# A change to a kernel

A Trainium2 kernel in raw Bass. Each change is traced through the code before it is run; then its result is given, and at the end why.

## The inputs

From the reference program:

~~~python
kernel_name = 'mk_audio_tower_d1_tok_audfeat512_r4_428c8b'
~~~

The reference program's inputs, by name, type and shape:

~~~text
x: float32 [16, 512, 128]
L0_tok_W0: float32 [128, 1024]
L0_tok_b0: float32 [128]
L0_tok_pos0: float32 [1, 127, 128]
L0_tok_W1: float32 [128, 2048]
L0_tok_b1: float32 [128]
L0_tok_pos1: float32 [1, 63, 128]
L0_tok_W2: float32 [128, 4096]
L0_tok_b2: float32 [128]
L0_tok_pos2: float32 [1, 31, 128]
L0_tok_scale_emb: float32 [3, 128]
L0_attn_w_qkv: float32 [384, 128]
L0_attn_w_agg: float32 [128, 128]
L0_attn_b_agg: float32 [128]
L0_ffn_expert_weights: float32 [1024, 2]
L0_ffn_expert_indices: int32 [1024, 2]
L0_ffn_w1: float32 [8, 128, 512]
L0_ffn_w2: float32 [8, 512, 128]
~~~

## The kernel

This version passes the check below. Parts that the changes do not touch are left out, as marked.

~~~python
from contextlib import ExitStack
import concourse.bass as bass
from concourse import mybir
F32 = mybir.dt.float32
F32R = mybir.dt.float32r
I32 = mybir.dt.int32
U32 = mybir.dt.uint32
ALU = mybir.AluOpType
ACT = mybir.ActivationFunctionType
AX_X = mybir.AxisListType.X
P = 128
BATCH, CTX = 16, 512
PATCHES = (8, 16, 32)
N_SCALE = tuple((CTX - p) // (p // 2) + 1 for p in PATCHES)
N_AT = (0, N_SCALE[0], N_SCALE[0] + N_SCALE[1])
N = sum(N_SCALE)
N0 = 104
N1 = N - N0
TILE_N = (N0, N1)
NE = N + 1
NB = -(-N // 32)
TAPS = sum(PATCHES)
TAP_AT = (0, PATCHES[0], PATCHES[0] + PATCHES[1])
GROUP = 8
GROUPS = BATCH // GROUP
HEADS, DH = 8, 16
HALF = HEADS // 2
EPS = 1e-5
PHASES = 4
T_FFN, TOP_K, EXPERTS, FFN = 1024, 2, 8, 512
FC = FFN // P
N_TILES = T_FFN * TOP_K // P + EXPERTS - 1
FFN_B = -(-T_FFN // N)
FJ = 2 * FFN_B
COLS = FJ * TOP_K
def ffn_rows(b, t):
    return max(0, min(TILE_N[t], T_FFN - N * b - N0 * t))
FFN_TILES = [(b, t) for b in range(FFN_B) for t in range(2) if ffn_rows(b, t)]
def table(b, t):
    return FFN_B * t + b
ROW = 132
ID, WEIGHT = P, P + 1
NO_TOKEN = 4096.0
E0 = 7
ROUND_TILES = (3, 3, 3, 3, 3, 3, 3, 2)
ROUNDS = len(ROUND_TILES)
ROUND = max(ROUND_TILES)
TILES_BEFORE = [sum(ROUND_TILES[:n]) for n in range(ROUNDS + 1)]
assert TILES_BEFORE[-1] == N_TILES
WT_PARTS = ((0, 4), (4, 8), (8, 16), (16, 24), (24, 32), (32, 40), (40, 48), (48, 56))
X_SUBS = (2, 2)
X_PARTS = (tuple((0, 0, ph, ph + 1) for ph in range(PHASES))
           + tuple((g, sub, ph, ph + 2) for g, sub in ((0, 1), (1, 0), (1, 1)) for ph in (0, 2)))
def unit(scale, g, b0, nb):
    return scale, g, ((0, N_SCALE[scale], b0, nb),)
UNITS = (unit(0, 0, 0, 4), unit(1, 0, 0, 4), unit(2, 0, 0, 8), unit(0, 0, 4, 4), unit(1, 0, 4, 4),
         unit(0, 1, 0, 4), unit(1, 1, 0, 8), unit(2, 1, 0, 8), unit(0, 1, 4, 4))
FIRST = 3
UNIT_AT = {0: 0, 1: 127, 2: 190}
PLAN = {-2: (0, 3, 11, 0, 0, 0), -1: (0, 4, 6, 0, 12, 12), 0: (16, 8, 0, 0, 7, 8), 1: (0, 5, 4, 0, 9, 6), 2: (0, 5, 5, 0, 9, 5),
        3: (0, 4, 5, 0, 16, 10), 4: (0, 8, 8, 0, 14, 6), 5: (0, 8, 8, 0, 12, 6), 6: (0, 5, 4, 0, 9, 6)}
PLACES = 6
MAX_ROW = (1, 3)
FIRST_ZEROS = 13
LAST_ZEROS = (3, 3)
FIRSTS = (0, 2, 1, 0)
SECOND = (2, 1, 0, 1)
C_IDENT, C_TRI, C_ONES, C_IOTA = 0, P, 2 * P, 3 * P
C_THR = C_IOTA + COLS * EXPERTS
C_LT = C_THR + P
C_TILE = C_LT + 64
C_IDS = C_TILE + N_TILES * EXPERTS
C_SEL = C_IDS + COLS
C_FREE = C_SEL + 2 * P
C_END = C_FREE + 1
def piece_cols(piece):
    return piece[1] * piece[3]
FIRST_TAPS = (0, 1, 4, 5, 2, 3, 6, 7)
def steps_of(u):
    scale, g, pieces = UNITS[u]
    if u == 0:
        return [(u, k, i, c) for k in range(3) for c in FIRST_TAPS for i in range(len(pieces))]
    ks = (0, 1, 2) if u < FIRST else (0, 2, 1)
    return [(u, k, i, c) for i in range(len(pieces)) for k in ks for c in range(PATCHES[scale])]
LEFT = [s for u in range(FIRST, len(UNITS)) for s in steps_of(u)]
def unit_ends():
    ends, at = {}, 0
    for c in sorted(PLAN):
        for half in range(2):
            much = sum(PLAN[c][3:] if half else PLAN[c][:3])
            for s in LEFT[at:at + much]:
                if s == steps_of(s[0])[-1]:
                    assert s is LEFT[at + much - 1], (c, half, s)
                    ends[(c, half)] = s[0]
            at += much
    assert at == len(LEFT), (at, len(LEFT))
    return ends
UNIT_ENDS = unit_ends()
def units_for(b):
    return 1 + max(u for u, (scale, g, pieces) in enumerate(UNITS)
                   if any(GROUP * g + p[2] <= b < GROUP * g + p[2] + p[3] for p in pieces))
def x_parts_for(g, piece, taps):
    first, n, b0, nb = piece
    size = GROUP // X_SUBS[g]
    subs = range(b0 // size, (b0 + nb - 1) // size + 1)
    phases = {c % PHASES for c in taps}
    return 1 + max(m for m, (gg, sub, p0, p1) in enumerate(X_PARTS)
                   if gg == g and sub in subs and phases & set(range(p0, p1)))
def build(nc, x0, x1, wt, pos, bias, wqkv, wagg, bagg, consts, ew, ei, w1, w2, z0, out):
    with ExitStack() as ctx:
        def sb(name, shape, dt=F32):
            return ctx.enter_context(nc.sbuf_tensor(name, shape, dt))
        def sem(name):
            return ctx.enter_context(nc.semaphore(name))
# ... lines 115 to 171 left out
        with nc.sbuf_tensor("counts", [P, 2, COLS, EXPERTS], F32) as counts, \
                nc.sbuf_tensor("onehot", [P, COLS, EXPERTS], F32) as onehot, \
                nc.sbuf_tensor("ahead0", [P, 16 + COLS, EXPERTS], F32) as ahead0, \
                nc.sbuf_tensor("ahead1", [P, 16 + COLS, EXPERTS], F32) as ahead1, \
                nc.sbuf_tensor("rank", [P, COLS, EXPERTS], F32) as rank, \
                nc.sbuf_tensor("cmp_t", [P, EXPERTS, 16], F32) as cmp_t, \
                nc.sbuf_tensor("te_t", [P, N_TILES, EXPERTS], F32) as te_t:
# ... lines 179 to 182 left out
        def x_shape(g):
            return [P, X_SUBS[g], PHASES, CTX // PHASES, GROUP // X_SUBS[g]]
        with nc.sbuf_tensor("x_raw0", x_shape(0), F32) as x_raw0, \
                nc.sbuf_tensor("x_hi0", x_shape(0), F32R) as x_hi0, \
                nc.sbuf_tensor("x_raw1", x_shape(1), F32) as x_raw1, \
                nc.sbuf_tensor("x_hi1", x_shape(1), F32R) as x_hi1, \
                nc.sbuf_tensor("w_raw", [P, TAPS, P], F32) as w_raw, \
                nc.sbuf_tensor("w_hi", [P, TAPS, P], F32R) as w_hi:
            pass
        with nc.sbuf_tensor("x_lo0", x_shape(0), F32R) as x_lo0, \
                nc.sbuf_tensor("x_gap0", x_shape(0), F32), \
                nc.sbuf_tensor("x_lo1", x_shape(1), F32R) as x_lo1, \
                nc.sbuf_tensor("x_gap1", x_shape(1), F32), \
                nc.sbuf_tensor("w_lo", [P, TAPS, P], F32R) as w_lo:
# ... lines 197 to 207 left out
        s_ps = ctx.enter_context(nc.psum_tensor("s_ps", [P, 4, 512], F32))
        m_ps = ctx.enter_context(nc.psum_tensor("m_ps", [P, 3, 512], F32))
        e_ps = ctx.enter_context(nc.psum_tensor("e_ps", [P, 512], F32))
        last_probs = w1_sb[:].rearrange("p e f -> p (e f)")[:, 0:2 * HALF * 2 * NE].rearrange(
            "p (b t u n) -> p b t u n", b=2, t=HALF, u=2)
        def q_hi(b):
            return pair_a[:, b % 2, :, 0]
        def k_a(b):
            return pair_a[:, b % 2, :, 1]
        def q_lo(b):
            return pair_b[:, b % 2, :, 1]
        def k_b(b):
            return pair_b[:, b % 2, :, 0]
        def qk_ps():
            return m_ps[:, 0, 0:2 * N].rearrange("p (w n) -> p w n", w=2)
        def agg_bank(b):
            return e_ps[:, 2 * P:4 * P] if b == BATCH - 2 else m_ps[:, 0, 2 * P:4 * P]
        def pair_of(banks):
            return m_ps[:, 1:3] if banks == 2 else s_ps[:, 2 * banks:2 * banks + 2]
        z_dram = nc.dram_tensor("z_slots", (N_TILES * P, ROW), F32, kind="Internal").ap()
# ... lines 228 to 235 left out
        zero_set, z_cleared = sem("zero_set"), sem("z_cleared")
# ... lines 237 to 251 left out
        max_half, max_placed, nmaxT_ready = sem("max_half"), sem("max_placed"), sem("nmaxT_ready")
        s2_done, probs_ready = sem("s2_done"), sem("probs_ready")
        pv_done, o_raw_ready, o_tok_ready = sem("pv_done"), sem("o_raw_ready"), sem("o_tok_ready")
        rden_ready, o_ready, oT_ready = sem("rden_ready"), sem("o_ready"), sem("oT_ready")
        agg_done, h1_ready = sem("agg_done"), sem("h1_ready")
        stored = [sem(f"stored{i}") for i in range(2)]
        route = sem("route")
        onehot_ready, counted, counts_ready, routed = (
            sem("onehot_ready"), sem("counted"), sem("counts_ready"), sem("routed"))
        stats2_ready, mv2_ready = sem("stats2_ready"), sem("mv2_ready")
        eps2_added, rstd2_ready, z2_ready = sem("eps2_added"), sem("rstd2_ready"), sem("z2_ready")
        z2_twice, idx_ready, slot_w_ready = sem("z2_twice"), sem("idx_ready"), sem("slot_w_ready")
        scattered = [sem(f"scattered{i}") for i in range(2)]
        zs_in, zs_turned, zsT_ready = sem("zs_in"), sem("zs_turned"), sem("zsT_ready")
        w1_ready, w2_ready, hid_done, hidT_ready = sem("w1_ready"), sem("w2_ready"), sem("hid_done"), sem("hidT_ready")
        y_done, y_ready = sem("y_done"), sem("y_ready")
        y_last_done, y_last = sem("y_last_done"), sem("y_last")
        y_out = [sem(f"y_out{i}") for i in range(2)]
        first_stored, pairs_ready = sem("first_stored"), sem("pairs_ready")
        block = ctx.enter_context(nc.Block())
        @block.sync
        def _(sp):
            def load_wt(n):
                lo, hi = WT_PARTS[n]
                sp.dma_start(w_raw[:, lo:hi], wt[:, lo:hi]).then_inc(wt_in[n], 16)
            def load_x(m):
                g, sub, p0, p1 = X_PARTS[m]
                sp.dma_start(x_raw[g][:, sub, p0:p1], x_of[g][:, sub, p0:p1]).then_inc(x_in[m], 16)
            load_x(0)
# ... lines 281 to 304 left out
            def load_experts(lo, hi):
                sp.wait_ge(tok_done, units_for(GROUP - 1))
                sp.dma_start(w1_sb[:, lo:hi], w1[lo:hi].rearrange("e h f -> h e f")).then_inc(w1_in, 16)
                sp.dma_start(w2_sb[:, lo:hi], w2[lo:hi].rearrange("e (c p) d -> p e c d", p=P)).then_inc(w2_in, 16)
            def place(b, pair, odd, u, parts):
                half = HALF * DH
                to, of = pair[odd:P:2, b % 2, u], qk[half * u:half * (u + 1), parts]
                sp.dma_start(to.bitcast(F32), of.bitcast(F32)).then_inc(qk_placed[b % 2], 16)
# ... lines 313 to 325 left out
            def store_h1k(b):
                sp.wait_ge(h1_ready, b + 1)
                sp.dma_start(out[b][0:N0, :], h1k[0:N0, b, 0, :]).then_inc(first_stored, 16)
                sp.dma_start(out[b][N0:N, :], h1k[0:N1, b, 1, :]).then_inc(first_stored, 16)
            def store_h1(b):
                sp.wait_ge(h1_ready, b + 1)
                if b == BATCH - 1:
                    for i in range(2):
                        sp.wait_ge(y_out[i], 16 * sum(ROUND_TILES[i::2]))
                sp.dma_start(out[b][0:N0, :], h1[0:N0, b % 2, 0, :]).then_inc(stored[b % 2], 16)
                if b == BATCH - 1:
                    return
                sp.dma_start(out[b][N0:N, :], h1[0:N1, b % 2, 1, :]).then_inc(stored[b % 2], 16)
            def load_zs(n):
                if n:
                    sp.wait_ge(zs_turned, n)
                    sp.wait_ge(idx_ready, n)
                    sp.wait_ge(slot_w_ready, n)
                sp.dma_start(zs[:, 0:ROUND_TILES[n], :],
                             z_dram[TILES_BEFORE[n] * P:TILES_BEFORE[n + 1] * P, :].rearrange("(i p) d -> p i d", p=P)
                             ).then_inc(zs_in, 16)
# ... lines 347 to 370 left out
        def _(pool):
# ... lines 372 to 384 left out
            def stage1(b):
                if b == 0:
                    pool.wait_ge(agg_in, 32)
                pool.wait_ge(mv_ready, b * 2 + 2)
                g.tensor_tensor(var_eps[:], mv[:, :, 1], eps_t[:], ALU.add).then_inc(eps_added, 1)
                pool.wait_ge(eps_added, b + 1)
                g.tensor_tensor(rstd[:], var_eps[:], mhalf_t[:], ALU.pow).then_inc(rstd_ready, 1)
            def keep_h(b):
                pool.wait_ge(z_ready, b * 2 + 2)
                if b > 3:
                    pool.wait_ge(h1_ready, b - 3)
                g.tensor_tensor(hb[:, b % 4], h_sb[:], bagg_sb[:].unsqueeze(1).to_broadcast([P, 2, P]),
                                ALU.add).then_inc(hb_ready, 1)
            def ffn_rstd(b):
                pool.wait_ge(mv2_ready, 2 * b + 2)
                g.tensor_tensor(var_eps2[:], mv2[:, :, 1], eps_t[:], ALU.add).then_inc(eps2_added, 1)
                pool.wait_ge(eps2_added, b + 1)
                g.tensor_tensor(rstd2[:], var_eps2[:], mhalf_t[:], ALU.pow).then_inc(rstd2_ready, 1)
# ... lines 403 to 415 left out
            def scatter(b, t, k):
                n, col = ffn_rows(b, t), table(b, t) * TOP_K + k
                g.indirect_dma_start(
                    z_dram, bass.IndirectOffsetOnAxis(ap=slot_u[0:n, col:col + 1], axis=0),
                    z2[0:n, b % 2, t, k, :], None).then_inc(scattered[b % 2], 16)
            def first_scores(b, blk):
                pool.wait_ge(s1_done, 2 * b + blk + 1)
            def second_scores(b, blk):
                pool.wait_ge(s2_done, 2 * b + blk + 1)
            def scatter_y(n, i):
                if not (0 <= n < ROUNDS and i < ROUND_TILES[n]):
                    return
                if n == ROUNDS - 1:
                    pool.wait_ge(y_last, i + 1)
                else:
                    pool.wait_ge(y_ready, TILES_BEFORE[n] + i + 1)
                if i == 0:
                    pool.wait_ge(idx_ready, n + 1)
                if i:
                    pool.wait_ge(y_out[n % 2], 16 * (sum(ROUND_TILES[n % 2:n:2]) + i))
                elif n:
                    pool.wait_ge(y_out[(n - 1) % 2], 16 * sum(ROUND_TILES[(n - 1) % 2:n:2]))
                else:
                    pool.wait_ge(first_stored, 32 * FFN_B)
# ... lines 440 to 442 left out
            def fetch_w1(n, lo, hi):
                if not 0 <= n < ROUNDS:
                    return
                for i in range(lo, min(hi, ROUND_TILES[n])):
                    e = pool.value_load(te_i[0:1, TILES_BEFORE[n] + i:TILES_BEFORE[n] + i + 1],
                                        min_val=0, max_val=EXPERTS - 1)
                    if n:
                        pool.wait_ge(hid_done, TILES_BEFORE[n - 1] + i + 1)
                    g.tensor_copy(w1_now[:, i, :],
                                  w1_sb[:, bass.ds(e, 1), :].rearrange("p a f -> p (a f)")).then_inc(w1_ready, 1)
            def fetch_w2(n):
                if not 0 <= n < ROUNDS:
                    return
                for i in range(ROUND_TILES[n]):
                    e = pool.value_load(te_i[0:1, TILES_BEFORE[n] + i:TILES_BEFORE[n] + i + 1],
                                        min_val=0, max_val=EXPERTS - 1)
                    if n:
                        pool.wait_ge(y_done, n)
                    g.tensor_copy(w2_now[:, i].rearrange("p c d -> p (c d)"),
                                  w2_sb[:, bass.ds(e, 1), :, :].rearrange("p a c d -> p (a c d)")).then_inc(w2_ready, 1)
# ... lines 463 to 513 left out
        def _(act):
            s = nc.scalar
            def h_copy(b):
                act.wait_ge(h_turned, b + 1)
                if b:
                    act.wait_ge(hb_ready, b)
                    act.wait_ge(z_ready, 2 * b)
                s.copy(h_sb[:], m_ps[:, 1, 0:2 * P].rearrange("p (t d) -> p t d", t=2)).then_inc(h_ready, 1)
            def zT_copy(b):
                act.wait_ge(z_turned, b + 1)
                s.copy(zT[:], m_ps[:, 2, 0:N]).then_inc(zT_ready, 1)
            def qk_high(b):
                act.wait_ge(qk_done, b + 1)
                if b:
                    act.wait_ge(qk_placed[(b - 1) % 2], 16 * PLACES * ((b - 1) // 2 + 1))
                s.copy(qk[:, 0:2, 0:N], qk_ps()).then_inc(qk_hi_ready, 1)
            def exps(b, blk):
                n = TILE_N[blk]
                act.wait_ge(s2_done, 2 * b + blk + 1)
                for f in range(2):
                    s.activation(probs[0:n, blk, 2 * f:2 * f + 2].rearrange("p t u n -> p t (u n)"),
                                 s_ps[0:n, 2 * f:2 * f + 2, 0:2 * NE], ACT.Exp,
                                 scale=DH ** -0.5).then_inc(probs_ready, 1)
            def half_nmaxT_copy(b):
                act.wait_ge(max_placed, b + 1)
                s.copy(nmaxT[0:64], e_ps[0:64, 0:NE]).then_inc(max_half, 1)
            def o_raw_copy(b):
                act.wait_ge(pv_done, b + 1)
                if b:
                    act.wait_ge(o_tok_ready, b)
                s.copy(o_raw[:].rearrange("p r j i -> p r (j i)")[:, :, 0:N],
                       m_ps[:, 0, 0:2 * N].rearrange("p (r n) -> p r n", r=2)).then_inc(o_raw_ready, 1)
            def weigh_y(n):
                if not 0 <= n < ROUNDS - 1:
                    return
                act.wait_ge(y_done, n + 1)
                if n >= 2:
                    act.wait_ge(y_out[n % 2], 16 * sum(ROUND_TILES[n % 2:n:2]))
                act.wait_ge(slot_w_ready, n + 1)
                for i in range(ROUND_TILES[n]):
                    at = TILES_BEFORE[n] + i
                    s.activation(y_sb[:, n % 2, i, :], e_ps[:, i * P:(i + 1) * P], ACT.Copy,
                                 scale=slot_w[:, at:at + 1]).then_inc(y_ready, 1)
            def last_y(i):
                n, at = ROUNDS - 1, TILES_BEFORE[ROUNDS - 1] + i
                act.wait_ge(y_last_done, i + 1)
                if i == 0:
                    act.wait_ge(y_out[n % 2], 16 * sum(ROUND_TILES[n % 2:n:2]))
                    act.wait_ge(slot_w_ready, n + 1)
                s.activation(y_sb[:, n % 2, i, :], e_ps[:, i * P:(i + 1) * P], ACT.Copy,
                             scale=slot_w[:, at:at + 1]).then_inc(y_last, 1)
            def last_exps(b):
                act.wait_ge(w1_ready, N_TILES)
                for i, (banks, f, blk) in enumerate(zip(SECOND, (0, 0, 1, 1), (0, 1, 0, 1))):
                    n = TILE_N[blk]
                    if i == 2:
                        o_raw_copy(b - 1)
                    act.wait_ge(s2_done, 2 * b + i + 1)
                    s.activation(last_probs[0:n, blk, 2 * f:2 * f + 2].rearrange("p t u n -> p t (u n)"),
                                 pair_of(banks)[0:n, :, 0:2 * NE], ACT.Exp, scale=DH ** -0.5).then_inc(probs_ready, 1)
            def gelu(n, i):
                if not (0 <= n < ROUNDS and i < ROUND_TILES[n]):
                    return
                act.wait_ge(hid_done, TILES_BEFORE[n] + i + 1)
                s.activation(hidT[:, i].rearrange("p c s -> p (c s)"), e_ps[:] if i % 2 else m_ps[:, 1, :],
                             ACT.Gelu).then_inc(hidT_ready, 1)
            def load_table(func):
                s.activation(warm[func][:], c_sb[:, C_ONES:C_ONES + 1], func)
            def hi_w(n):
                lo, hi = WT_PARTS[n]
                act.wait_ge(wt_in[n], 16)
                s.copy(w_hi[:, lo:hi], w_raw[:, lo:hi]).then_inc(w_hi_ready, 1)
            def hi_x(m):
                g, sub, p0, p1 = X_PARTS[m]
                act.wait_ge(x_in[m], 16)
                s.copy(x_hi[g][:, sub, p0:p1], x_raw[g][:, sub, p0:p1]).then_inc(x_hi_ready, 1)
            def counts_copy():
                act.wait_ge(counted, 2)
                s.copy(counts[:].rearrange("p a c e -> p (a c e)"),
                       s_ps[:, 3, 0:2 * COLS * EXPERTS]).then_inc(counts_ready, 1)
# ... lines 594 to 610 left out
            counts_copy()
            act.wait_ge(consts_in, 16)
            load_table(ACT.Exp)
            act.wait_ge(pads_set, 1)
            for c in range(-2, BATCH):
                n = c - E0
# ... lines 617 to 653 left out
                if n == ROUNDS - 1:
                    last_y(1)
            act.wait_ge(h1_ready, BATCH + 1)
            for i in range(2):
                act.wait_ge(y_out[i], 16 * sum(ROUND_TILES[i::2]))
            s.dma_start(out[BATCH - 1][N0:N, :], h1[0:N1, (BATCH - 1) % 2, 1, :]).then_inc(stored[(BATCH - 1) % 2], 16)
        @block.vector
        def _(dve):
# ... lines 662 to 679 left out
            def lo_w(n):
                lo, hi = WT_PARTS[n]
                dve.wait_ge(w_hi_ready, n + 1)
                v.tensor_tensor(w_lo[:, lo:hi], w_raw[:, lo:hi], w_hi[:, lo:hi].bitcast(F32),
                                ALU.subtract).then_inc(w_lo_ready, 1)
            def lo_x(m):
                g, sub, p0, p1 = X_PARTS[m]
                dve.wait_ge(x_hi_ready, m + 1)
                v.tensor_tensor(x_lo[g][:, sub, p0:p1], x_raw[g][:, sub, p0:p1],
                                x_hi[g][:, sub, p0:p1].bitcast(F32), ALU.subtract).then_inc(x_lo_ready, 1)
            steps = [0]
            def link(ins):
                steps[0] += 1
                ins.then_inc(route, 1)
                dve.wait_ge(route, steps[0])
            def prepare_consts():
                dve.wait_ge(consts_in, 16)
                v.tensor_copy(ident_r[:], ident).then_inc(consts_r, 1)
            def prepare_comb():
                dve.wait_ge(small_in, 32)
                for i in range(3):
                    cs = comb[:, N_AT[i]:N_AT[i] + N_SCALE[i]]
                    v.tensor_scalar(cs, cs, bias_sb[:, i:i + 1], bias_sb[:, 3 + i:4 + i], ALU.add,
                                    ALU.add).then_inc(comb_ready, 1)
                for a in ahead:
                    v.memset(a[:, 0:16, :], 0.0).then_inc(comb_ready, 1)
                dve.wait_ge(comb_ready, 5)
            def route_onehot():
                dve.wait_ge(idx_in, 16)
                link(v.tensor_copy(ei_f[:], ei_sb[:].rearrange("p j k -> p (j k)")))
                v.tensor_tensor(onehot[:], ei_f[:].unsqueeze(2).to_broadcast([P, COLS, EXPERTS]),
                                c_sb[:, C_IOTA:C_IOTA + COLS * EXPERTS].rearrange("p (c e) -> p c e", e=EXPERTS),
                                ALU.is_equal).then_inc(onehot_ready, 1)
            def route_ahead():
                dve.wait_ge(counts_ready, 1)
                link(v.tensor_copy(ahead[0][:, 16:], counts[:, 0]))
                at = 0
                for d in (1, 2, 4, 8, 16):
                    link(v.tensor_tensor(ahead[1 - at][:, 16:], ahead[at][:, 16:],
                                         ahead[at][:, 16 - d:16 + COLS - d], ALU.add))
                    at = 1 - at
            def route_tiles():
                total = ahead[1][:, 15 + COLS, :]
                link(v.tensor_tensor(cmp_t[:], total.unsqueeze(2).to_broadcast([P, EXPERTS, 16]),
                                     c_sb[:, C_THR:C_THR + P].rearrange("p (e m) -> p e m", m=16), ALU.is_gt))
                link(v.tensor_reduce(tiles_e[:], cmp_t[:], AX_X, ALU.add))
                link(v.tensor_tensor(lt_t[:], tiles_e[:].unsqueeze(1).to_broadcast([P, EXPERTS, EXPERTS]),
                                     c_sb[:, C_LT:C_LT + 64].rearrange("p (e f) -> p e f", f=EXPERTS), ALU.mult))
                link(v.tensor_reduce(base_e[:], lt_t[:], AX_X, ALU.add))
            def route_ends():
                link(v.tensor_tensor(end_e[:], base_e[:], tiles_e[:], ALU.add))
                link(v.tensor_scalar(base_s[:], base_e[:], float(P), None, ALU.mult))
            def route_pairs():
                dve.wait_ge(ew_in, 16)
                ids = c_sb[:, C_IDS:C_IDS + COLS].rearrange("p (j k) -> p j k", k=TOP_K)
                e = ei_f[:].rearrange("p (j k) -> p j k", k=TOP_K)
                v.tensor_copy(ids_t[:], ids)
                link(v.tensor_tensor(same[:], e[:, :, 0], e[:, :, 1], ALU.is_equal))
                v.tensor_scalar(same_id[:], same[:], NO_TOKEN, None, ALU.mult)
                link(v.tensor_tensor(same_w[:], same[:], ew_sb[:, :, 1], ALU.mult))
                v.tensor_tensor(ew_sb[:, :, 0], ew_sb[:, :, 0], same_w[:], ALU.add)
                link(v.tensor_tensor(ew_sb[:, :, 1], ew_sb[:, :, 1], same_w[:], ALU.subtract))
                v.tensor_tensor(ids_t[:, :, 1], ids_t[:, :, 1], same_id[:], ALU.add).then_inc(pairs_ready, 1)
# ... lines 743 to 753 left out
            def late_h_copy(b):
                dve.wait_ge(h_turned, b + 1)
                dve.wait_ge(hb_ready, b)
                v.tensor_copy(h_sb[:], m_ps[:, 1, 0:2 * P].rearrange("p (t d) -> p t d", t=2)).then_inc(h_ready, 1)
            def ln_stats(b):
                dve.wait_ge(h_ready, b + 1)
                for t in range(2):
                    v.bn_stats(stats[:, t, :], h_sb[:, t, :]).then_inc(stats_ready, 1)
                dve.wait_ge(stats_ready, b * 2 + 2)
                for t in range(2):
                    v.bn_aggr(mv[:, t, :], stats[:, t, :]).then_inc(mv_ready, 1)
            def ln_z(b):
                dve.wait_ge(rstd_ready, b + 1)
                for t in range(2):
                    v.tensor_scalar(z_sb[:, t, :], h_sb[:, t, :], mv[:, t, 0:1], rstd[:, t:t + 1],
                                    ALU.subtract, ALU.mult).then_inc(z_ready, 1)
            def set_units():
                dve.wait_ge(pads_set, 1)
                for u in range(2):
                    v.tensor_copy(pair_b[:, :, u, 0, 0:N],
                                  c_sb[:, C_SEL + P * u:C_SEL + P * u + 1].unsqueeze(1).to_broadcast([P, 2, N])
                                  ).then_inc(units_set, 1)
            def qk_low(b):
                dve.wait_ge(qk_hi_ready, b + 1)
                if b:
                    dve.wait_ge(qk_placed[(b - 1) % 2], 16 * PLACES * ((b - 1) // 2 + 1))
                v.tensor_tensor(qk[:, 2:4, 0:N], qk_ps(), qk[:, 0:2, 0:N].bitcast(F32),
                                ALU.subtract).then_inc(qk_lo_ready, 1)
            def v_copy(b):
                dve.wait_ge(v_done, b + 1)
                if b < 2:
                    dve.wait_ge(pads_set, 2)
                v.tensor_copy(v_aug[:, b % 2, :, :, 0:DH],
                              m_ps[:, 0, 0:2 * P].rearrange("p (t h d) -> p t h d", t=2, h=HEADS)).then_inc(v_ready, 1)
            def maxima(b, blk):
                n = TILE_N[blk]
                dve.wait_ge(s1_done, 2 * b + blk + 1)
                for f in range(2):
                    src = s_ps[0:n, 2 * f:2 * f + 2, 0:2 * NE].rearrange("p t (u n) -> p t u n", u=2)[:, :, :, 0:N]
                    v.tensor_reduce(nmax[0:n, blk, 2 * f:2 * f + 2, MAX_ROW[0]:MAX_ROW[1] + 1:2], src, AX_X, ALU.max,
                                    negate=True).then_inc(max_ready, 1)
            def last_maxima(b):
                for i, (banks, f, blk) in enumerate(zip(FIRSTS, (0, 0, 1, 1), (0, 1, 0, 1))):
                    n = TILE_N[blk]
                    dve.wait_ge(s1_done, 2 * b + i + 1)
                    src = pair_of(banks)[0:n, :, 0:2 * NE].rearrange("p t (u n) -> p t u n", u=2)[:, :, :, 0:N]
                    v.tensor_reduce(nmax[0:n, blk, 2 * f:2 * f + 2, MAX_ROW[0]:MAX_ROW[1] + 1:2], src, AX_X, ALU.max,
                                    negate=True).then_inc(max_ready, 1)
            def take_max(b):
                dve.wait_ge(max_placed, b + 1)
                dve.wait_ge(qk_placed[b % 2], 16 * PLACES * (b // 2 + 1))
                v.tensor_tensor(q_max[:, :, 0:N], q_lo(b)[:, :, 0:N].bitcast(F32),
                                m_ps[:, 2, 0:N].unsqueeze(1).to_broadcast([P, 2, N]), ALU.add).then_inc(max_in, 1)
            def nmaxT_copy(b):
                dve.wait_ge(max_placed, b + 2)
                v.tensor_copy(nmaxT[64:P], e_ps[64:P, 0:NE]).then_inc(nmaxT_ready, 1)
            def turn(b):
                dve.wait_ge(o_raw_ready, b + 1)
                v.transpose(o_tok[:].rearrange("p r j i -> p (r j i)"),
                            o_raw[:].rearrange("p r j i -> p (r j i)")).then_inc(o_tok_ready, 1)
            def norm(b):
                dve.wait_ge(o_tok_ready, b + 1)
                v.reciprocal(rden[:], o_tok[:, :, :, DH]).then_inc(rden_ready, 1)
                dve.wait_ge(rden_ready, b + 1)
                v.tensor_tensor(o_sb[:].rearrange("p j r d -> p r j d"), o_tok[:, :, :, 0:DH],
                                rden[:].unsqueeze(3).to_broadcast([P, 2, NB, DH]), ALU.mult).then_inc(o_ready, 1)
                dve.wait_ge(o_ready, b + 1)
                if b:
                    dve.wait_ge(agg_done, b)
                v.transpose(o_T[:], o_sb[:].rearrange("p j r d -> p (j r d)")).then_inc(oT_ready, 1)
            def residual(b):
                dve.wait_ge(agg_done, b + 1)
                dve.wait_ge(hb_ready, b + 1)
                if b < FFN_B:
                    dst = h1k[:, b]
                else:
                    dst = h1[:, b % 2]
                    if b - 2 >= FFN_B:
                        dve.wait_ge(stored[b % 2], 32 * ((b - FFN_B) // 2))
                if b < BATCH - 2:
                    dve.wait_ge(v_done, b + 3)
                v.tensor_tensor(dst, agg_bank(b).rearrange("p (t d) -> p t d", t=2), hb[:, b % 4], ALU.add).then_inc(h1_ready, 1)
            def last_pads(b):
                dve.wait_ge(o_raw_ready, b)
                dve.wait_ge(probs_ready, 4 * b + 1)
                v.memset(m_ps[:, 0:2, N:32 * NB], 1.0).then_inc(pads_set, 1)
            def last_norm(b):
                for r in range(2):
                    dve.wait_ge(pv_done, b + 1 + r)
                    v.transpose(o_tok[:, r].rearrange("p j i -> p (j i)"), m_ps[:, r, 0:32 * NB]).then_inc(o_tok_ready, 1)
                    dve.wait_ge(o_tok_ready, b + 1 + r)
                    v.reciprocal(rden[:, r], o_tok[:, r, :, DH]).then_inc(rden_ready, 1)
                    dve.wait_ge(rden_ready, b + 1 + r)
                    v.tensor_tensor(o_sb[:, :, r, :], o_tok[:, r, :, 0:DH],
                                    rden[:, r].unsqueeze(2).to_broadcast([P, NB, DH]), ALU.mult).then_inc(o_ready, 1)
                dve.wait_ge(o_ready, b + 2)
                dve.wait_ge(agg_done, b)
                v.transpose(o_T[:], o_sb[:].rearrange("p j r d -> p (j r d)")).then_inc(oT_ready, 1)
            def last_residual(b):
                dve.wait_ge(stored[b % 2], 32 * ((b - FFN_B) // 2))
                for t in range(2):
                    n = TILE_N[t]
                    dve.wait_ge(agg_done, b + 1 + t)
                    v.tensor_tensor(h1[0:n, b % 2, t, :], s_ps[0:n, t, 0:P], hb[0:n, b % 4, t, :],
                                    ALU.add).then_inc(h1_ready, 1)
            def ffn_stats(b):
                dve.wait_ge(h1_ready, b + 1)
                for t in range(2):
                    v.bn_stats(stats2[:, t, :], h1k[:, b, t, :]).then_inc(stats2_ready, 1)
                dve.wait_ge(stats2_ready, 2 * b + 2)
                for t in range(2):
                    v.bn_aggr(mv2[:, t, :], stats2[:, t, :]).then_inc(mv2_ready, 1)
            def ffn_z(b):
                dve.wait_ge(rstd2_ready, b + 1)
                if b >= 2:
                    dve.wait_ge(scattered[b % 2], 16 * TOP_K * 2 * (b // 2))
                for t in range(2):
                    v.tensor_scalar(z2[:, b % 2, t, 0, 0:P], h1k[:, b, t, :], mv2[:, t, 0:1], rstd2[:, t:t + 1],
                                    ALU.subtract, ALU.mult).then_inc(z2_ready, 1)
            def zsT_evac(n):
                if not 0 <= n < ROUNDS:
                    return
                m = ROUND_TILES[n]
                dve.wait_ge(zs_turned, n + 1)
                v.tensor_copy(zsT[:, 0:m, :].rearrange("p i s -> p (i s)"), e_ps[:, 0:m * P]).then_inc(zsT_ready, 1)
                v.tensor_copy(slot_w[:, TILES_BEFORE[n]:TILES_BEFORE[n + 1]], zs[:, 0:m, WEIGHT]).then_inc(slot_w_ready, 1)
                v.tensor_scalar(idx_u[:, TILES_BEFORE[n]:TILES_BEFORE[n + 1]], zs[:, 0:m, ID], c_sb[:, C_FREE:C_FREE + 1], None,
                                ALU.min).then_inc(idx_ready, 1)
# ... lines 882 to 969 left out
        def _(pe):
            def tok(u, k, i, c):
# ... lines 972 to 996 left out
                if (u, k, i, c) == steps_of(u)[-1]:
                    mm.then_inc(tok_done, 1)
            def tok_waits(u, k, i, c):
                scale, g, pieces = UNITS[u]
                taps = (c,) if u == 0 else range(PATCHES[scale])
                if k == 0:
                    if i == 0 and u > FIRST:
                        pe.wait_ge(hT_ready, u)
                    pe.wait_ge(x_hi_ready, x_parts_for(g, pieces[i], taps))
                elif k == 1:
                    pe.wait_ge(x_lo_ready, x_parts_for(g, pieces[i], taps))
            def keep(much, done, count):
                if much:
                    pe.wait_ge(done, count)
                for _ in range(much):
                    pe.matmul(m_ps[:, 2, 0:P], zero[:], zero[:], start=True, stop=True)
            left = list(LEFT)
            def tok_some(much):
                for _ in range(much):
                    u, k, i, c = left.pop(0)
                    if c == 0:
                        tok_waits(u, k, i, c)
                    tok(u, k, i, c)
            def h_turn(b):
                pe.wait_ge(hT_ready, units_for(b))
                if b:
                    pe.wait_ge(h_ready, b)
                n = b - 2 - E0
                if 0 <= n < ROUNDS:
                    pe.wait_ge(hidT_ready, TILES_BEFORE[n] + (ROUND_TILES[n] - 1) // 2 * 2 + 1)
                h = hT[:, b // GROUP, b % GROUP]
                pe.transpose(m_ps[0:N0, 1, 0:P], h[:, 0:N0], ident)
                pe.transpose(m_ps[0:N1, 1, P:2 * P], h[:, N0:N], ident).then_inc(h_turned, 1)
            def z_turn(b):
                pe.wait_ge(z_ready, b * 2 + 2)
                pe.transpose(m_ps[:, 2, 0:N0], z_sb[0:N0, 0, :], ident[0:N0, 0:N0])
                pe.transpose(m_ps[:, 2, N0:N], z_sb[0:N1, 1, :], ident[0:N1, 0:N1]).then_inc(z_turned, 1)
            def project_qk(b):
                pe.wait_ge(zT_ready, b + 1)
                if b >= 2:
                    pe.wait_ge(o_raw_ready, b - 1)
                elif b == 1:
                    pe.wait_ge(v_ready, 1)
                for w in range(2):
                    mm = pe.matmul(m_ps[:, 0, w * N:(w + 1) * N], wqkv_sb[:, w, :], zT[:], start=True, stop=True)
                mm.then_inc(qk_done, 1)
            def project_v(b):
                pe.wait_ge(qk_lo_ready, b + 1)
                pe.matmul(m_ps[0:N0, 0, 0:P], zT[:, 0:N0], wqkv_sb[:, 2, :], start=True, stop=True)
                pe.matmul(m_ps[0:N1, 0, P:2 * P], zT[:, N0:N], wqkv_sb[:, 2, :], start=True,
                          stop=True).then_inc(v_done, 1)
            def four(dst, a, b, blk, u, start, stop, heads=range(HALF)):
                n = TILE_N[blk]
                for i, t in enumerate(heads):
                    rs = slice(32 * t, 32 * t + 32)
                    mm = pe.matmul(dst[0:n, i, u * NE:(u + 1) * NE], a[rs, u, N0 * blk:N0 * blk + n],
                                   b[rs, u, :], start=start, stop=stop)
                return mm
            def s1(b, blk):
                if blk == 0:
                    pe.wait_ge(qk_placed[b % 2], 16 * PLACES * (b // 2 + 1))
                    if b:
                        pe.wait_ge(probs_ready, 4 * b)
                    else:
                        pe.wait_ge(hT_ready, FIRST)
                        pe.wait_ge(counts_ready, 1)
                else:
                    pe.wait_ge(max_ready, 4 * b + 2)
                for u in range(2):
                    four(s_ps, q_hi(b), k_a(b), blk, u, True, False)
                    mm = four(s_ps, q_lo(b), k_b(b), blk, u, False, True)
                mm.then_inc(s1_done, 1)
            def s1_pair(b, i):
                f, blk = divmod(i, 2)
                if i == 0:
                    pe.wait_ge(qk_placed[b % 2], 16 * PLACES * (b // 2 + 1))
                    pe.wait_ge(probs_ready, 4 * b - 1)
                elif i == 1:
                    pe.wait_ge(h1_ready, b - 1)
                    pe.wait_ge(hidT_ready, N_TILES - 1)
                elif i == 2:
                    pe.wait_ge(probs_ready, 4 * b)
                else:
                    pe.wait_ge(max_ready, 4 * b + 1)
                heads, dst = range(2 * f, 2 * f + 2), pair_of(FIRSTS[i])
                for u in range(2):
                    four(dst, q_hi(b), k_a(b), blk, u, True, False, heads)
                    mm = four(dst, q_lo(b), k_b(b), blk, u, False, True, heads)
                mm.then_inc(s1_done, 1)
            def place_pair(b, f):
                pe.wait_ge(max_ready, 4 * b + 2 + 2 * f)
                if f == 0:
                    pe.wait_ge(y_last, ROUND_TILES[-1])
                for blk in range(2):
                    n = TILE_N[blk]
                    w = N0 if blk == 0 else NE - N0
                    mm = pe.matmul(e_ps[64 * f:64 * f + 64, N0 * blk:N0 * blk + w],
                                   nmax[0:n, blk, 2 * f:2 * f + 2].rearrange("p t r -> p (t r)").bitcast(F32),
                                   ident[0:n, 0:w], start=True, stop=True)
                mm.then_inc(max_placed, 1)
            def s2_pair_products(b, i):
                f, blk = divmod(i, 2)
                if i < 3:
                    pe.wait_ge(max_ready, 4 * b + 2 + i)
                else:
                    pe.wait_ge(probs_ready, 4 * b + 2)
                heads, dst = range(2 * f, 2 * f + 2), pair_of(SECOND[i])
                for u in range(2):
                    four(dst, k_a(b), q_hi(b), blk, u, u == 0, False, heads)
                    four(dst, k_b(b), q_lo(b), blk, u, False, False, heads)
            def s2_pair_maxima(b, i):
                f, blk = divmod(i, 2)
                n, dst = TILE_N[blk], pair_of(SECOND[i])
                if f:
                    pe.wait_ge(nmaxT_ready, 1)
                else:
                    pe.wait_ge(max_half, 1)
                pe.wait_ge(consts_r, 2)
                for u in range(2):
                    for t in range(2):
                        rs = slice(32 * (2 * f + t), 32 * (2 * f + t) + 32)
                        mm = pe.matmul(dst[0:n, t, u * NE:(u + 1) * NE], sel_r[rs, u, 0:n], nmaxT[rs, :],
                                       start=False, stop=(u == 1))
                mm.then_inc(s2_done, 1)
            def place_max(b):
                pe.wait_ge(max_ready, b * 4 + 4)
                pe.wait_ge(zT_ready, b + 2)
                for blk in range(2):
                    n = TILE_N[blk]
                    w = N0 if blk == 0 else NE - N0
                    mm = pe.matmul(m_ps[:, 2, N0 * blk:N0 * blk + w], nmax[0:n, blk].rearrange("p t r -> p (t r)"),
                                   ident_r[0:n, 0:w], start=True, stop=True)
                mm.then_inc(max_placed, 1)
            def s2(b, blk):
                if blk == 0:
                    pe.wait_ge(max_ready, 4 * b + 4)
                else:
                    pe.wait_ge(probs_ready, 4 * b + 2)
                for u in range(2):
                    four(s_ps, k_a(b), q_hi(b), blk, u, u == 0, False)
                pe.wait_ge(max_in, b + 1)
                for u in range(2):
                    mm = four(s_ps, k_b(b), q_max, blk, u, False, u == 1)
                mm.then_inc(s2_done, 1)
            def pv(b, rs=range(2)):
                pe.wait_ge(probs_ready, b * 4 + 4)
                pe.wait_ge(v_ready, b + 2)
                if b:
                    pe.wait_ge(h1_ready, b)
                for r in rs:
                    for blk in range(2):
                        n = TILE_N[blk]
                        for t in range(HALF):
                            mm = pe.matmul(m_ps[32 * t:32 * t + 32, 0, r * N:(r + 1) * N],
                                           v_aug[0:n, b % 2, blk, HALF * r + t, :],
                                           probs[0:n, blk, t, r, 0:N], start=(blk == 0), stop=(blk == 1))
                if rs[-1] == 1:
                    mm.then_inc(pv_done, 1)
            def last_pv(b, blk):
                pe.wait_ge(probs_ready, b * 4 + 3 + blk)
                if blk == 0:
                    pe.wait_ge(v_ready, b + 1)
                    pe.wait_ge(pads_set, 3)
                n = TILE_N[blk]
                for r in range(2):
                    for t in range(HALF):
                        mm = pe.matmul(m_ps[32 * t:32 * t + 32, r, 0:N], v_aug[0:n, b % 2, blk, HALF * r + t, :],
                                       last_probs[0:n, blk, t, r, 0:N], start=(blk == 0), stop=(blk == 1))
                    if blk:
                        mm.then_inc(pv_done, 1)
            def aggregate(b):
                pe.wait_ge(oT_ready, b + 1)
                bank = agg_bank(b)
                if b + 1 < BATCH - 1:
                    pe.wait_ge(qk_lo_ready, b + 3)
                else:
                    pe.wait_ge(max_half, 1)
                    pe.wait_ge(nmaxT_ready, 1)
                pe.matmul(bank[0:N0, 0:P], o_T[:, 0:N0], wagg_sb[:], start=True, stop=True)
                pe.matmul(bank[0:N1, P:2 * P], o_T[:, N0:N], wagg_sb[:], start=True, stop=True).then_inc(agg_done, 1)
            def last_aggregate(b):
                pe.wait_ge(oT_ready, b + 1)
                pe.wait_ge(probs_ready, 4 * b + 4)
                pe.matmul(s_ps[0:N0, 0, 0:P], o_T[:, 0:N0], wagg_sb[:], start=True, stop=True).then_inc(agg_done, 1)
                pe.matmul(s_ps[0:N1, 1, 0:P], o_T[:, N0:N], wagg_sb[:], start=True, stop=True).then_inc(agg_done, 1)
            def zs_turn(n):
                if not 0 <= n < ROUNDS:
                    return
                pe.wait_ge(zs_in, 16 * (n + 1))
                if n:
                    pe.wait_ge(hidT_ready, TILES_BEFORE[n - 1] + 2)
                else:
                    pe.wait_ge(hT_ready, len(UNITS))
                    pe.wait_ge(w2_in, 16 * EXPERTS // 2)
                for i in range(ROUND_TILES[n]):
                    mm = pe.transpose(e_ps[:, i * P:(i + 1) * P], zs[:, i, 0:P], ident)
                mm.then_inc(zs_turned, 1)
            def hidden(n, i):
                if not (0 <= n < ROUNDS and i < ROUND_TILES[n]):
# ... lines 1196 to 1198 left out
                if i == 0:
                    pe.wait_ge(h_ready, min(E0 + n + 2, BATCH))
                elif i == 1:
                    if n:
                        pe.wait_ge(y_ready, TILES_BEFORE[n])
                else:
                    pe.wait_ge(hidT_ready, TILES_BEFORE[n] + i - 1)
                for c in range(FC):
                    mm = pe.matmul((e_ps if i % 2 else m_ps[:, 1])[:, c * P:(c + 1) * P],
                                   w1_now[:, i, c * P:(c + 1) * P], zsT[:, i, :], start=True, stop=True)
                mm.then_inc(hid_done, 1)
            def down(n, lo, hi):
                if not 0 <= n < ROUNDS:
                    return
                for i in range(lo, min(hi, ROUND_TILES[n])):
                    pe.wait_ge(w2_ready, TILES_BEFORE[n] + i + 1)
                    if i == 0:
                        pe.wait_ge(hidT_ready, TILES_BEFORE[n + 1])
                        pe.wait_ge(zsT_ready, min(n + 2, ROUNDS))
                    elif n == ROUNDS - 1:
                        pe.wait_ge(y_last, i)
                    for c in range(FC):
                        mm = pe.matmul(e_ps[:, i * P:(i + 1) * P], hidT[:, i, c, :],
                                       w2_now[:, i, c, :],
                                       start=(c == 0), stop=(c == FC - 1))
                    if n == ROUNDS - 1:
                        mm.then_inc(y_last_done, 1)
                    elif i == ROUND_TILES[n] - 1:
                        mm.then_inc(y_done, 1)
            pe.wait_ge(zero_set, 1)
            for _ in range(FIRST_ZEROS):
                pe.matmul(e_ps[:, 0:P], zero[:], zero[:], start=True, stop=True)
            for u in range(FIRST):
                for s in steps_of(u):
                    if s[3] == 0 or u == 0:
                        tok_waits(*s)
                        if u == 2 and s[1:3] == (2, 0):
                            pe.wait_ge(consts_in, 16)
                            pe.wait_ge(onehot_ready, 1)
                            oh, cols = onehot[:].rearrange("p c e -> p (c e)"), COLS * EXPERTS
                            for i, at in enumerate((C_ONES, C_TRI)):
                                pe.matmul(s_ps[:, 3, i * cols:(i + 1) * cols], c_sb[:, at:at + P], oh,
                                          start=True, stop=True).then_inc(counted, 1)
                    tok(*s)
            pe.wait_ge(consts_r, 1)
            pe.wait_ge(psum_set, 1)
            pe.wait_ge(wqkv_in, 16)
            pe.wait_ge(agg_in, 32)
            def last_cycle(b):
                s1_pair(b, 0)
                s1_pair(b, 1)
                down(ROUNDS - 1, 1, ROUND)
                s1_pair(b, 2)
                pv(b - 1, range(0, 1))
                s1_pair(b, 3)
                place_pair(b, 0)
                s2_pair_products(b, 0)
                s2_pair_maxima(b, 0)
                pv(b - 1, range(1, 2))
                s2_pair_products(b, 1)
                s2_pair_maxima(b, 1)
                place_pair(b, 1)
                s2_pair_products(b, 2)
                s2_pair_maxima(b, 2)
                s2_pair_products(b, 3)
                s2_pair_maxima(b, 3)
                keep(LAST_ZEROS[0], probs_ready, 4 * b + 1)
                last_pv(b, 0)
                last_pv(b, 1)
                aggregate(b - 1)
                keep(LAST_ZEROS[1], probs_ready, 4 * b + 4)
                last_aggregate(b)
            for c in range(-2, BATCH):
                if c == BATCH - 1:
                    last_cycle(c)
                    continue
                n = c - E0
                here, ahead1, ahead2, behind = 0 <= c < BATCH, 0 <= c + 1 < BATCH, c + 2 < BATCH, c - 1 >= 0
                p0, p1, p2, pm, p3, p4 = PLAN.get(c, (0, 0, 0, 0, 0, 0))
# ... lines 1278 to 1281 left out
                if behind:
                    pv(c - 1)
                tok_some(p0)
                if here:
# ... lines 1286 to 1296 left out
                tok_some(p1)
                if here:
                    place_max(c)
                tok_some(p2)
                if n >= 0:
                    zs_turn(n + 1)
                tok_some(pm)
                if here:
                    s2(c, 0)
                if ahead2 and n >= 0:
                    h_turn(c + 2)
                tok_some(p3)
                down(n, 0, 1 if n == ROUNDS - 1 else 2)
                if here:
                    s2(c, 1)
                if behind:
                    aggregate(c - 1)
                if ahead1:
                    project_v(c + 1)
                if n < ROUNDS - 1:
                    down(n, 2, ROUND)
                tok_some(p4)
                if n >= 0:
                    hidden(n + 1, 0)
def constants(np):
# ... lines 1322 to 1325 left out
    c[:, C_IOTA:C_IOTA + COLS * EXPERTS] = np.tile(np.arange(EXPERTS), COLS)
    c[:, C_THR:C_THR + P] = np.tile(np.arange(16) * P, EXPERTS)
# ... lines 1328 to 1338 left out
def by_table(np, a, rest):
    out = np.full((P, FJ, TOP_K), rest, a.dtype)
    for b, t in FFN_TILES:
        n, at = ffn_rows(b, t), N * b + N0 * t
        out[0:n, table(b, t)] = a[at:at + n]
    return out
def free_slots(np):
    rows = np.zeros((N_TILES * P, ROW), np.float32)
    rows[:, ID] = NO_TOKEN
    return rows
def kernel(**inputs):
# ... lines 1350 to 1374 left out
    aps = [nc.dram_tensor(k, v.shape, mybir.dt.from_np(v.dtype), kind="ExternalInput").ap() for k, v in arrays.items()]
    out = nc.dram_tensor("out", (BATCH, N, P), F32, kind="ExternalOutput").ap()
# ... lines 1377 to 1380 left out
~~~

## The check

Each version is built for the chip and then run in the instruction-level simulator with its race detector on. The run must end, and the outputs must be finite and agree with the reference within bounds. A version can fail by a data race, a semaphore race, a deadlock, NaN or inf, wrong values, a read of memory that it has not written, or a refusal by the build. The simulator fills memory that was never written with NaN and refuses most reads of bytes that still belong to an earlier tile.

## Change 1, to the kernel above

~~~diff
--- before.py
+++ after.py
@@ -63,8 +63,8 @@
 MAX_ROW = (1, 3)
 FIRST_ZEROS = 13
 LAST_ZEROS = (3, 3)
-FIRSTS = (0, 2, 1, 0)
-SECOND = (2, 1, 0, 1)
+FIRSTS = (0, 1, 2, 0)
+SECOND = (1, 2, 0, 1)
 C_IDENT, C_TRI, C_ONES, C_IOTA = 0, P, 2 * P, 3 * P
 C_THR = C_IOTA + COLS * EXPERTS
 C_LT = C_THR + P
@@ -265,7 +265,7 @@
         zs_in, zs_turned, zsT_ready = sem("zs_in"), sem("zs_turned"), sem("zsT_ready")
         w1_ready, w2_ready, hid_done, hidT_ready = sem("w1_ready"), sem("w2_ready"), sem("hid_done"), sem("hidT_ready")
         y_done, y_ready = sem("y_done"), sem("y_ready")
-        y_last_done, y_last = sem("y_last_done"), sem("y_last")
+        y_last = sem("y_last")
         y_out = [sem(f"y_out{i}") for i in range(2)]
         first_stored, pairs_ready = sem("first_stored"), sem("pairs_ready")
         block = ctx.enter_context(nc.Block())
@@ -556,7 +556,7 @@
                                  scale=slot_w[:, at:at + 1]).then_inc(y_ready, 1)
             def last_y(i):
                 n, at = ROUNDS - 1, TILES_BEFORE[ROUNDS - 1] + i
-                act.wait_ge(y_last_done, i + 1)
+                act.wait_ge(y_done, ROUNDS)
                 if i == 0:
                     act.wait_ge(y_out[n % 2], 16 * sum(ROUND_TILES[n % 2:n:2]))
                     act.wait_ge(slot_w_ready, n + 1)
@@ -835,7 +835,7 @@
                 v.tensor_tensor(dst, agg_bank(b).rearrange("p (t d) -> p t d", t=2), hb[:, b % 4], ALU.add).then_inc(h1_ready, 1)
             def last_pads(b):
                 dve.wait_ge(o_raw_ready, b)
-                dve.wait_ge(probs_ready, 4 * b + 1)
+                dve.wait_ge(probs_ready, 4 * b + 2)
                 v.memset(m_ps[:, 0:2, N:32 * NB], 1.0).then_inc(pads_set, 1)
             def last_norm(b):
                 for r in range(2):
@@ -1072,10 +1072,10 @@
                     pe.wait_ge(qk_placed[b % 2], 16 * PLACES * (b // 2 + 1))
                     pe.wait_ge(probs_ready, 4 * b - 1)
                 elif i == 1:
+                    pe.wait_ge(probs_ready, 4 * b)
+                elif i == 2:
                     pe.wait_ge(h1_ready, b - 1)
                     pe.wait_ge(hidT_ready, N_TILES - 1)
-                elif i == 2:
-                    pe.wait_ge(probs_ready, 4 * b)
                 else:
                     pe.wait_ge(max_ready, 4 * b + 1)
                 heads, dst = range(2 * f, 2 * f + 2), pair_of(FIRSTS[i])
@@ -1099,7 +1099,7 @@
                 if i < 3:
                     pe.wait_ge(max_ready, 4 * b + 2 + i)
                 else:
-                    pe.wait_ge(probs_ready, 4 * b + 2)
+                    pe.wait_ge(probs_ready, 4 * b + 1)
                 heads, dst = range(2 * f, 2 * f + 2), pair_of(SECOND[i])
                 for u in range(2):
                     four(dst, k_a(b), q_hi(b), blk, u, u == 0, False, heads)
@@ -1215,15 +1215,11 @@
                     if i == 0:
                         pe.wait_ge(hidT_ready, TILES_BEFORE[n + 1])
                         pe.wait_ge(zsT_ready, min(n + 2, ROUNDS))
-                    elif n == ROUNDS - 1:
-                        pe.wait_ge(y_last, i)
                     for c in range(FC):
                         mm = pe.matmul(e_ps[:, i * P:(i + 1) * P], hidT[:, i, c, :],
                                        w2_now[:, i, c, :],
                                        start=(c == 0), stop=(c == FC - 1))
-                    if n == ROUNDS - 1:
-                        mm.then_inc(y_last_done, 1)
-                    elif i == ROUND_TILES[n] - 1:
+                    if i == ROUND_TILES[n] - 1:
                         mm.then_inc(y_done, 1)
             pe.wait_ge(zero_set, 1)
             for _ in range(FIRST_ZEROS):
@@ -1245,24 +1241,22 @@
             pe.wait_ge(wqkv_in, 16)
             pe.wait_ge(agg_in, 32)
             def last_cycle(b):
-                s1_pair(b, 0)
-                s1_pair(b, 1)
-                down(ROUNDS - 1, 1, ROUND)
-                s1_pair(b, 2)
+                for i in range(3):
+                    s1_pair(b, i)
                 pv(b - 1, range(0, 1))
                 s1_pair(b, 3)
                 place_pair(b, 0)
                 s2_pair_products(b, 0)
                 s2_pair_maxima(b, 0)
-                pv(b - 1, range(1, 2))
                 s2_pair_products(b, 1)
                 s2_pair_maxima(b, 1)
+                pv(b - 1, range(1, 2))
                 place_pair(b, 1)
                 s2_pair_products(b, 2)
                 s2_pair_maxima(b, 2)
                 s2_pair_products(b, 3)
                 s2_pair_maxima(b, 3)
-                keep(LAST_ZEROS[0], probs_ready, 4 * b + 1)
+                keep(LAST_ZEROS[0], probs_ready, 4 * b + 2)
                 last_pv(b, 0)
                 last_pv(b, 1)
                 aggregate(b - 1)
@@ -1306,7 +1300,7 @@
                 if ahead2 and n >= 0:
                     h_turn(c + 2)
                 tok_some(p3)
-                down(n, 0, 1 if n == ROUNDS - 1 else 2)
+                down(n, 0, 2)
                 if here:
                     s2(c, 1)
                 if behind:
~~~

### Trace

1. Diff inventory.
- `FIRSTS`/`SECOND`: bank pairs for the last batch become (0,1,2,0) and (1,2,0,1). Pair 0 is `s_ps` banks 0-1, pair 1 is `s_ps` 2-3, pair 2 is `m_ps` 1-2.
- Semaphore `y_last_done` goes; `last_y` waits `y_done >= ROUNDS`.
- `last_pads`: probs_ready 4b+1 becomes 4b+2.
- `s1_pair`: waits of i=1 and i=2 exchange.
- `s2_pair_products`: i=3 waits 4b+1 in place of 4b+2.
- `down`: the `y_last` wait between last-round tiles and the separate increment go.
- `last_cycle`: the `down` call goes, second `pv(b-1)` half moves after s2 pair 1, first `keep` waits 4b+2.
- Main loop: `down(n, 0, 2)` for every round.

2. Constants: N = 127+63+31 = 221, NE = 222, NB = 7, N_TILES = 16+7 = 23, ROUNDS = 8, last round has tiles 21 and 22. BATCH = 16, so `last_cycle` has b = 15; n = 7 falls at c = 14. Each pair bank uses 2*NE = 444 of 512 fp32 columns.

3. First scores, b=15. i=0 writes `s_ps` 0-1 after `probs_ready >= 59`. exps(14,0) gives 57, 58; exps(14,1) with f=0 gives 59 and is the reader of banks 0-1. i=1 now writes `s_ps` 2-3: is exps(14,1), f=1, finished? Its increment is 60, and the moved line `pe.wait_ge(probs_ready, 4 * b)` is 60. The bank is free.

4. i=2 now writes `m_ps` 1-2. Bank 1 was last read by gelu of an even tile: tile 21 (round 7, i=0) makes hidT_ready 22 = `N_TILES - 1`, which is waited. Bank 2 held place_max(14), read by take_max(14); `s2(14,0)` already waited `max_in >= 15`. Earlier h and z turns there were consumed before those products could exist. The `h1_ready >= 14` wait moves with the pair. i=3 writes `s_ps` 0-1 after `max_ready >= 61`, the first maxima, which read pair 0.

5. Do the maxima follow the same places? `last_maxima` zips `FIRSTS` with the same f and blk lists: pair 0 gives 61, pair 1 gives 62, pair 2 gives 63, pair 0 gives 64. Waits s1_done 31 to 34 line up with one increment per `s1_pair`. Could residual(13) lie behind `last_maxima` on Vector and lock up? The old i=1 needed h1_ready 14 in the middle of the same function, so the unchanged Vector order already has it ahead.

6. Second scores.
- i=0 writes pair 1 after max_ready 62, the reader of pair 1.
- i=1 writes pair 2 after 63, the reader of pair 2.
- i=2 writes pair 0 after 64, the reader of pair 0's second filling.
- i=3 writes pair 1 again. Its previous content is s2 i=0, read by the first Exp in `last_exps`, which makes probs_ready 61. The new wait is 4*15+1 = 61. Exact.
`last_exps` takes banks from the same `SECOND`, with s2_done 31 to 34.

7. Accumulation bits. In `four(dst, k_a(b), q_hi(b), blk, u, u == 0, False, heads)` u=0 sets first_mm and u=1 fills disjoint columns of the same bank. The Trainium skill's PSUM page says first_mm clears the bank over written quadrants; 104 and 117 output partitions both round to four quadrants. So u=1 finds clear bits in the new bank choices too, and `s2_pair_maxima` adds with start=False. Within a pair, head 2f+t always goes to bank t from its own row strip, so concurrently running row tiles do not meet in one bank; refills wait on a reader.

8. Collisions among engines around the new places. Exp i=1 reads `m_ps` 1-2 while `pv(14, range(1, 2))` writes `m_ps` bank 0: distinct banks. Exp i=0 reads `s_ps` 2-3 while PE fills `s_ps` 0-1. First-score i=3 fills `s_ps` 0-1 while Vector reads pair 1 or 2. No overlap.

9. `last_pads` writes columns 221:224 of `m_ps` banks 0 and 1. Bank 1's Exp is now i=1, with probs_ready 62 = 4*15+2, matching the new wait. Bank 0 is released by o_raw_ready 15. `keep(..., 4 * b + 2)` writes bank 2 after that same Exp. `last_pv(15,0)` waits 63 and pads_set 3, so both output banks are free. Does the stronger pads wait create a cycle? `o_raw_copy(b - 1)` stands at i == 2 in `last_exps`, after Exp i=1 on Scalar, so o_raw_ready 15 already implied 62. Nothing new is held up.

10. Moving the second pv half: pv_done 15 now comes after s2 i=1. That pair needs max_ready 63, max_half and consts_r, none of which needs o_raw(14). `o_raw_copy(14)` comes after Exp i=1 on Scalar, which s2 i=1 can satisfy first. place_pair(15,1) needs 64 from `last_maxima`. No circle. The two halves still use `m_ps` bank 0 with disjoint columns, and each group is complete before the next half starts.

11. Last FFN round. At c=14 `down(7, 0, 2)` runs i=0 after w2_ready 22, hidT_ready 23 and zsT_ready 8. Gelu of tile 22 read `e_ps` and is covered by 23. i=1 needs w2_ready 23: `fetch_w2(7)` copies both tiles back to back after y_done 7, so it does not wait on this round. It increments `y_done` at i=1, giving 8. Rounds 0-6 each give one at i=2 through `down(n, 2, ROUND)`; the count is 7 before.

12. Does dropping `y_last` expose `e_ps` to PE writing while Scalar reads? `last_y(0)` now waits `y_done >= 8`, met only after both tiles are written. The next PE write to `e_ps` is place_pair(15,0), with `y_last >= 2`. zs_turn(8) and hidden(8,0) return; aggregate(13) uses `m_ps`. Closed.

13. Could Scalar sit in `last_y(0)` while PE needs something behind it? The position of `last_y(0)` is left out. Formerly PE's tile 0 preceded it, and the only PE work added before its signal is tile 1, needing w2_ready 23 from Pool without a Scalar dependency. Tile 22's hidT wait already preceded tile 0. No new cycle. `y_last_done` has its creation, wait and increment all removed in the printed lines.

14. Tail. `e_ps[0:64]` and `e_ps[64:128]` are separate quadrants for half_nmaxT_copy and place_pair(15,1); aggregate(14) waits max_half and nmaxT_ready. last_aggregate writes `s_ps` 0-1 after probs_ready 64, past Exp i=2's 63.

15. Weighing. Every moved `probs_ready` count lands on the reader of the new bank. The riskiest new access is s2 i=3 refilling `s_ps` 2-3 after only probs_ready 61; it is closed by `SECOND[0]` = 1, whose Exp makes exactly that count. The earlier `down` tile is closed by `act.wait_ge(y_done, ROUNDS)` and place_pair's `y_last` wait. The forecast is a pass, with small doubt from left-out queue orders.

Verdict before the run: it passes the check (chance of passing: 94 in 100).

### Result

The version passed the check.

## Why change 1 passed

A near version failed with a data race:

~~~text
PsumBankConflict: PSUM bank conflict (core 0): PE WRITE(m_ps) and the earlier Activation READ(m_ps) both use PSUM bank 6, partitions 0-31, and nothing orders them: the earlier instruction is Activation instruction #202 and engine PE is only synchronized with Activation instructions through #201.
Prior Instruction I-1891 : ACT Activation wait:S[s2_done]>=32 out=[dt.float32@w1_sb_set+1776:[[4096, 117], [1, 888]]] in=[dt.float32@m_ps_set+512:[[1536, 117], [512, 2], [1, 444]], 0, 0.25, 0] func=ActivationFunctionType.Exp  update:S[probs_ready]++1
[cut]
~~~

From that version to this one:

~~~diff
--- before.py
+++ after.py
@@ -266,5 +266,5 @@
         w1_ready, w2_ready, hid_done, hidT_ready = sem("w1_ready"), sem("w2_ready"), sem("hid_done"), sem("hidT_ready")
         y_done, y_ready = sem("y_done"), sem("y_ready")
-        y_last_done, y_last = sem("y_last_done"), sem("y_last")
+        y_last = sem("y_last")
         y_out = [sem(f"y_out{i}") for i in range(2)]
         first_stored, pairs_ready = sem("first_stored"), sem("pairs_ready")
@@ -557,5 +557,5 @@
             def last_y(i):
                 n, at = ROUNDS - 1, TILES_BEFORE[ROUNDS - 1] + i
-                act.wait_ge(y_last_done, i + 1)
+                act.wait_ge(y_done, ROUNDS)
                 if i == 0:
                     act.wait_ge(y_out[n % 2], 16 * sum(ROUND_TILES[n % 2:n:2]))
@@ -1216,13 +1216,9 @@
                         pe.wait_ge(hidT_ready, TILES_BEFORE[n + 1])
                         pe.wait_ge(zsT_ready, min(n + 2, ROUNDS))
-                    elif n == ROUNDS - 1:
-                        pe.wait_ge(y_last, i)
                     for c in range(FC):
                         mm = pe.matmul(e_ps[:, i * P:(i + 1) * P], hidT[:, i, c, :],
                                        w2_now[:, i, c, :],
                                        start=(c == 0), stop=(c == FC - 1))
-                    if n == ROUNDS - 1:
-                        mm.then_inc(y_last_done, 1)
-                    elif i == ROUND_TILES[n] - 1:
+                    if i == ROUND_TILES[n] - 1:
                         mm.then_inc(y_done, 1)
             pe.wait_ge(zero_set, 1)
@@ -1261,5 +1257,5 @@
                 s2_pair_products(b, 3)
                 s2_pair_maxima(b, 3)
-                keep(LAST_ZEROS[0], probs_ready, 4 * b + 1)
+                keep(LAST_ZEROS[0], probs_ready, 4 * b + 2)
                 last_pv(b, 0)
                 last_pv(b, 1)
~~~

The pass depends on every later writer of a moved bank being ordered after the bank's new reader. With `SECOND = (1, 2, 0, 1)`, batch 15's second scores put i=1 in pair 2, `m_ps` banks 1 and 2. Its Exp reads them after `s2_done` 32 and raises `probs_ready` to 62.

The easiest place to miss is `keep`, whose filler matmuls write `m_ps[:, 2, 0:P]`. The passing line `keep(LAST_ZEROS[0], probs_ready, 4 * b + 2)` waits for 62, past that reader.

The near version waited `4 * b + 1`, which is 61, the Exp of i=0 on `s_ps` 2-3. Its message fits: the read starts at `m_ps_set+512` and spans two banks, waits `S[s2_done]>=32`, and is Activation #202, while PE is ordered only through #201. Bank 6 is `m_ps` bank 2, taking `s_ps` as banks 0-3. The PE instruction is cut; it is likely the first `keep` matmul. The refill by s2 i=3 also waits for only 61, but it writes `s_ps` 2-3, whose reader makes 61.

The rule comes from the message, and the Trainium skill's PSUM page states it too: a TensorE write and a ScalarE read of one bank and quadrant must be ordered. The `y_done` rewrite holds as well: `last_y` waits for 8, and `place_pair` waits for `y_last` 2 before reusing `e_ps`.

On a chip. No chip run of this version is shown, and a pass in the simulator leaves that open.

The trace in hindsight. The forecast was right. Step 9 decided it: it put `keep` on bank 2 "after that same Exp", with `probs_ready` 62. Step 6 matched each second-score refill to its reader, and steps 11 and 12 closed the round-7 handover. Step 15 ranked the s2 i=3 refill as riskiest, while the near run failed on bank 6, which step 9 had already closed. Step 13 rested on the left-out places of `last_y(0)` and of Pool's `fetch_w2`; the pass settles, for the simulator, that no deadlock arises there.

To carry over. When tiles are moved between PSUM banks, recount the wait of every later writer of those banks, filler matmuls such as `keep` included, against the increment of the bank's new last reader.
